# Window scores turned on TensorE through PSUM, in-place final affine, and a reordered last chunk without filler matmuls

A Trainium2 kernel in raw Bass, reviewed for correctness before it was run.

## The reference

~~~python
import numpy as np
import jax
import jax.numpy as jnp
def _softmax(x, axis=-1):
    return jax.nn.softmax(x, axis=axis)
def _gelu(x):
    return jax.nn.gelu(x, approximate=True)
def _silu(x):
    return jax.nn.silu(x)
def _sigmoid(x):
    return jax.nn.sigmoid(x)
def _layernorm(x, axis=-1, eps=1e-05):
    m = jnp.mean(x, axis=axis, keepdims=True)
    v = jnp.var(x, axis=axis, keepdims=True)
    return (x - m) / jnp.sqrt(v + eps)
def _scatter_add(tgt, idx, src, axis=0):
    return tgt.at[idx].add(src)
def _segment_sum(src, seg, n):
    return jax.ops.segment_sum(src, seg, n)
kernel_name = 'mk_gnn_preln_d1_gnn_r8_646952'
def setup_inputs(seed: int=0):
    np.random.seed(seed)
    _w = jnp.asarray
    def _rec_inputs():
        import jax
        import jax.numpy as jnp
        _gk = jax.random.key(seed)
        x = -0.000202 + 1 * jax.random.normal(jax.random.fold_in(_gk, 1), (12500, 64), jnp.float32)
        src = jax.random.randint(jax.random.fold_in(_gk, 2), (200000,), 0, 12500, jnp.int32)
        dst = jax.random.randint(jax.random.fold_in(_gk, 3), (200000,), 0, 12500, jnp.int32)
        _o = jnp.argsort(dst, stable=True)
        src = src[_o]
        dst = dst[_o]
        edge_attr_64 = -8.16379e-05 + 0.999858 * jax.random.normal(jax.random.fold_in(_gk, 12), (200000, 64), jnp.float32)
        return (x, src, dst, edge_attr_64)
    x, src, dst, edge_attr_64 = _rec_inputs()
    def _L0_gnn_setup():
        import jax, jax.numpy as jnp
        import numpy as np
        N_NODES = 12500
        N_EDGES = 200000
        IN_SIZE = 64
        OUT_SIZE = 64
        N_HEADS = 2
        NEG_SLOPE = 0.2
        BN_EPS = 1e-05
        key = jax.random.key(seed)
        ks = jax.random.split(key, 8)
        atom = jax.random.normal(ks[0], (N_NODES, IN_SIZE), dtype=jnp.float32)
        bond = jax.random.normal(ks[1], (N_EDGES, IN_SIZE), dtype=jnp.float32)
        W = jax.random.normal(ks[2], (IN_SIZE, OUT_SIZE * N_HEADS), dtype=jnp.float32) * 0.1
        attn_l = jax.random.normal(ks[3], (N_HEADS, OUT_SIZE), dtype=jnp.float32) * 0.1
        attn_r = jax.random.normal(ks[4], (N_HEADS, OUT_SIZE), dtype=jnp.float32) * 0.1
        bn_gamma = jnp.ones((OUT_SIZE,), dtype=jnp.float32)
        bn_beta = jnp.zeros((OUT_SIZE,), dtype=jnp.float32)
        src = jax.random.randint(ks[5], (N_EDGES,), 0, N_NODES, dtype=jnp.int32)
        dst = jax.random.randint(ks[6], (N_EDGES,), 0, N_NODES, dtype=jnp.int32)
        return {'atom': atom, 'bond': bond, 'W': W, 'attn_l': attn_l, 'attn_r': attn_r, 'bn_gamma': bn_gamma, 'bn_beta': bn_beta, 'src': src, 'dst': dst}
    _L0_gnn_all = _L0_gnn_setup()
    _L0_gnn_in = {k: v for k, v in _L0_gnn_all.items() if k in ('W', 'attn_l', 'attn_r', 'bn_gamma', 'bn_beta')}
    del _L0_gnn_all
    return {'x': x, 'src': src, 'dst': dst, 'edge_attr_64': edge_attr_64, 'L0_gnn_W': _L0_gnn_in['W'], 'L0_gnn_attn_l': _L0_gnn_in['attn_l'], 'L0_gnn_attn_r': _L0_gnn_in['attn_r'], 'L0_gnn_bn_gamma': _L0_gnn_in['bn_gamma'], 'L0_gnn_bn_beta': _L0_gnn_in['bn_beta']}
def reference(x, src, dst, edge_attr_64, L0_gnn_W, L0_gnn_attn_l, L0_gnn_attn_r, L0_gnn_bn_gamma, L0_gnn_bn_beta):
    import jax
    import jax.numpy as jnp
    def _L0_gnn_ref(atom, bond, W, attn_l, attn_r, bn_gamma, bn_beta, src, dst):
        import jax, jax.numpy as jnp
        import numpy as np
        N_NODES = 12500
        N_EDGES = 200000
        IN_SIZE = 64
        OUT_SIZE = 64
        N_HEADS = 2
        NEG_SLOPE = 0.2
        BN_EPS = 1e-05
        N = atom.shape[0]
        H, D = attn_l.shape
        h_edge = ((atom[src] + bond) @ W).reshape(-1, H, D)
        h_node = (atom @ W).reshape(-1, H, D)
        el = jnp.einsum('ehd,hd->eh', h_edge, attn_l)
        er = jnp.einsum('nhd,hd->nh', h_node, attn_r)
        s = el + er[dst]
        s = jnp.where(s > 0, s, NEG_SLOPE * s)
        smax = jax.ops.segment_max(s, dst, num_segments=N)
        ex = jnp.exp(s - smax[dst])
        denom = jax.ops.segment_sum(ex, dst, num_segments=N)
        alpha = ex / denom[dst]
        ft = jax.ops.segment_sum(h_edge * alpha[..., None], dst, num_segments=N)
        h = ft.mean(axis=1)
        mu = h.mean(axis=0)
        var = h.var(axis=0)
        h = (h - mu) / jnp.sqrt(var + BN_EPS) * bn_gamma + bn_beta
        h = jax.nn.relu(h)
        return h
    h = jnp.maximum(_layernorm(x, axis=-1), 0.0)
    x = x + _L0_gnn_ref(h, edge_attr_64, L0_gnn_W, L0_gnn_attn_l, L0_gnn_attn_r, L0_gnn_bn_gamma, L0_gnn_bn_beta, src, dst)
    return x
_drawn_inputs = setup_inputs
def setup_inputs(seed=0):
    import zlib
    import numpy as np
    out = dict(_drawn_inputs(seed))
    spreads = {'L0_gnn_bn_gamma': (1.0, 0.2), 'L0_gnn_bn_beta': (0.0, 0.1)}
    factors = {}
    for name, (base, spread) in spreads.items():
        noise = np.random.default_rng([zlib.crc32(name.encode()), seed]).standard_normal(out[name].shape)
        drawn = base * np.exp(spread * noise) if base else spread * noise
        out[name] = jnp.asarray(drawn.astype(out[name].dtype))
    for name, factor in factors.items():
        out[name] = (out[name] * factor).astype(out[name].dtype)
    return out
~~~

## The kernel before

This version passed the check below.

Parts that the change does not touch are left out, as marked.

~~~python
import concourse.bass as bass
from concourse import mybir
from contextlib import ExitStack
N, E, F, H = 12500, 200000, 64, 2
P = 128
EPP = 2
GROUP = P * EPP
WIN = 32
CG = 16
CT = CG * EPP
NQ = 4
GQ, TQ = CG // NQ, CT // NQ
RAW = 2
CHUNK = CG * GROUP
NCH = -(-E // CHUNK)
NGR = -(-E // GROUP)
NGP = NCH * CG
RP = 112
RG = NGP // RP
assert RP * RG == NGP
FULL = E // GROUP
TAIL = E - FULL * GROUP
assert FULL + 1 == NGR
FH = F + H
NB4 = 4
EPAD = NGP * GROUP
NACC = N + WIN
NP_, NB = 125, 100
assert NP_ * NB == N
PS = (0, 112, 125)
EW_ROWS = 12512
F1 = F + 1
BIG = 1.0e37
NEG_SLOPE, LN_EPS, BN_EPS = 0.2, 1e-5, 1e-5
BP = 96
GT = 125
SROW = H + H * (F + 1)
assert E % GT == 0 and N % GT == 0
NR = 2
ZBL = NP_ * NR
NZ = N // ZBL
assert NZ * ZBL == N
LAG = 2
BN6 = 6
PRE = NZ - 6
SP_TILES = range(4, NCH - 1, 2)
ACT_TILES = range(5, NCH - 1, 2)
SP_PARTS = (0, 64, 128)
ACT_PARTS = (0, 48, 64, 112, 128)
BATCH = 16
ZIN = NZ - 1
def z_upto(c):
    return max(0, min(c - LAG + 1 + 2 * (c == NCH - 1), ZIN))
def gnn_kernel(nc, x, src, dst, ea, w_l, gb_l, src_l, dst_l, dst_pad, dst_n, dst_r, base_l, base_q, ea_t, out):
    f32, i32, u8 = mybir.dt.float32, mybir.dt.int32, mybir.dt.uint8
    ALU, ACT, AX = mybir.AluOpType, mybir.ActivationFunctionType, mybir.AxisListType
    def view(ap, dims, off=0):
        return bass.AP(ap.tensor, ap.offset + off, [list(ap.ap[0])] + [list(d) for d in dims])
    with ExitStack() as ctx:
        def sb(name, shape, dt=f32):
            return ctx.enter_context(nc.sbuf_tensor(name, shape, dt))
        def sem(name):
            return ctx.enter_context(nc.semaphore(name))
        h_tab = nc.dram_tensor("h_tab", (N, FH), f32, kind="Internal").ap()
        er_tab = nc.dram_tensor("er_tab", ((EW_ROWS + WIN) * H,), f32, kind="Internal").ap()
        state_tab = nc.dram_tensor("state_tab", (N, SROW), f32, kind="Internal").ap()
        acc = sb("acc", [P, H, NACC])
        accf = acc[:, :, :].rearrange("p h n -> p (h n)")
        GS, ES, BS = CT * FH, CT * F1, CG // 2 * GROUP
        XR = GS + ES + BS
        work = sb("work", [P, XR + NZ * NR * F])
        assert XR <= NZ * NR * F and (NCH - 1) % 2 == 0
        gat = [view(work[:, :], [[CG * FH, EPP], [FH, CG], [1, FH]], i * XR) for i in range(2)]
        edge = [view(work[:, :], [[CG * F1, EPP], [F1, CG], [1, F1]], i * XR + GS) for i in range(2)]
        bt = [view(work[:, :], [[GROUP, CG // 2], [1, GROUP]], i * XR + GS + ES) for i in range(2)]
        xres = view(work[:, :], [[NR * F, NZ], [1, NR * F]], XR)
        zT = view(accf, [[NP_, NZ], [1, NP_]])
        zO = view(accf, [[NP_, NZ], [1, NP_]], NZ * NP_)
        assert 2 * NZ * NP_ <= H * NACC
        onehot = sb("onehot", [P, CT, WIN])
        scaled = sb("scaled", [P, CT, H, WIN])
        ohT_i = sb("ohT_i", [P, NB4, GROUP], i32)
        ohT = ohT_i[:, :, :].bitcast(f32)
        srcI = sb("srcI", [P, NCH, EPP, CG], i32)
        rel_i = sb("rel_i", [P, NCH, EPP, CG], i32)
        rel = rel_i[:, :, :, :].bitcast(f32)
        er_own = sb("er_own", [P, NCH, NB4, H])
        er_st = sb("er_st", [P, NB4, H, CG])
        own = sb("own", [P, NB4, CG])
        elh = sb("elh", [P, 2, EPP, H, CG])
        offs = sb("offs", [P, CG + P], i32)
        sp_tile = sb("sp_tile", [P, 2, FH])
        act_tile = sb("act_tile", [P, 2, FH])
        raw_mv = sb("raw_mv", [P, 2, EPP, CG])
        ident = sb("ident", [P, P])
        ones = sb("ones", [P, P])
        iota_i = sb("iota_i", [P, WIN], i32)
        part_i = sb("part_i", [P, 1], i32)
        part = sb("part", [P, 1])
# ... lines 100 to 121 left out
        TAILC, HEADC, CONNF, LINKF, CONNB, LINKB = range(6)
# ... lines 123 to 141 left out
        BOTH, MU, AVG, DEV, VAR, STD, SCALE, SHIFT = (slice(a, b) for a, b in ((0, 2), (2, 3), (3, 4), (4, 5), (5, 6), (6, 7),
# ... lines 143 to 145 left out
        GW = GROUP + 1
# ... lines 147 to 176 left out
        CLEAR = [(taken[0], H * NACC), (0, NB * F), (NB * F, 2 * NB * F), (2 * NB * F, taken[0])]
# ... lines 178 to 195 left out
        pt = [ctx.enter_context(nc.psum_tensor(f"pt{i}", [P, 512], f32)) for i in range(2)]
        p_s = ctx.enter_context(nc.psum_tensor("p_s", [P, 512], f32))
        p_m = ctx.enter_context(nc.psum_tensor("p_m", [P, 512], f32))
        p_r = ctx.enter_context(nc.psum_tensor("p_r", [P, 512], f32))
        p_q = ctx.enter_context(nc.psum_tensor("p_q", [P, 512], f32))
        po = [ctx.enter_context(nc.psum_tensor(f"po{i}", [P, 512], f32)) for i in range(2)]
        sT_ps = p_s[0:R2, 0:GROUP]
        p_e = p_m[:, 0:H * CT].rearrange("p (h j g) -> p h j g", h=H, j=EPP)
        fb_ps = p_m[0:F1, 64:64 + H]
        tgt = p_m[:, 128:128 + NCH * NB4]
        iota = p_m[:, 512 - WIN:512]
        sL = p_r[0:R2, 0:GROUP]
        row_ps = p_r[0:1, GROUP:GROUP + 6 * R2].rearrange("p (i r) -> p i r", i=6)
        cc_ps = p_r[0:R2, GROUP + 6 * R2:GROUP + 6 * R2 + 2]
        odd_ps = p_r[:, 0:1]
        ln_m, ln_r = p_r[:, 0:NB], p_r[:, NB:2 * NB]
        wb_ps = p_q[:, 0:H * F]
        far_m, far_r = (p_q[:, H * F + i * CT:H * F + (i + 1) * CT].rearrange("p (j g) -> p j g", j=EPP) for i in range(2))
        out_banks = [pt[0], pt[1], p_m, p_r, p_q, po[0], po[1]]
        QS = [(0, 24), (24, 48), (48, 72), (72, 100)]
        TURN = [(0, 2)] + [(b, b + 4) for b in range(2, NZ, 4)]
        assert TURN[-1][1] == NZ
        AFF = [(0, 2), (2, 6), (6, 10), (10, 18), (18, 26), (26, 38), (38, NZ)]
        OUT = [(0, 2), (2, 6), (6, 14), (14, 22), (22, 30), (30, 38), (38, 46), (46, NZ)]
# ... lines 220 to 229 left out
        drow_in = sem("drow_in")
        gat_in = [[sem(f"gat_in{q}_{k}") for k in range(NQ)] for q in range(2)]
        htab_in = sem("htab_in")
        ertab_in = sem("ertab_in")
        offs_in = sem("offs_in")
        offs_ok = sem("offs_ok")
        sp_rows_in = [sem(f"sp_rows_in{i}") for i in range(4)]
        act_rows_in = [sem(f"act_rows_in{i}") for i in range(4)]
        own_in = [sem(f"own_in{i}") for i in range(2)]
        xres_in = sem("xres_in")
        out_in = sem("out_in")
        const_ok = sem("const_ok")
        ident_ok = sem("ident_ok")
        ln_centred = sem("ln_centred")
        ln_squared = sem("ln_squared")
        ln_var = sem("ln_var")
# ... lines 246 to 340 left out
        SUMS = 2 * (NCH - 1) + len(sums_of(NCH - 1))
# ... lines 342 to 364 left out
        HT = [(i, min(i + 4, NB // EPP)) for i in range(0, NB // EPP, 4)]
        HT_OF = [[n for n, (i, _) in enumerate(HT) if b0 <= i * EPP < b1] for b0, b1 in QS]
# ... lines 367 to 371 left out
        ENG = mybir.EngineType
# ... lines 373 to 375 left out
        def _(sp):
            sp.dma_start(srcI[:, 0:RAW], src_l[:, 0:RAW]).then_inc(src0_in, 16)
            sp.dma_start(srcI[:, RAW:NCH], src_l[:, RAW:NCH]).then_inc(src_in, 16)
            sp.dma_start(drw_i[0:RP], bass.AP(dst_pad.tensor, 1, [[GROUP, RP], [RP * GROUP, RG], [1, GW]])).then_inc(drw_in, 16)
            def load_bond(c):
                if c >= 2:
                    sp.wait_ge(bond_turned, NQ * (c - 1))
                    sp.wait_ge(bond_scored, c - 1)
                sp.dma_start(bt[c % 2], ea_t[c]).then_inc(bt_in[c % 2], 16)
# ... lines 385 to 392 left out
            sp.dma_start(bases[:, :], base_l.rearrange("(p e) -> p e", p=1)).then_inc(bases_in, 16)
            sp.dma_start(base_b, bass.AP(base_l.tensor, 0, [[0, P], [1, NGP]])).then_inc(base_in, 16)
            for a in range(CG // NB4):
                sp.dma_start(base_4[a * WIN:(a + 1) * WIN].rearrange("p c b -> p (c b)"),
                             bass.AP(base_q.tensor, a * NCH * NB4, [[0, WIN], [1, NCH * NB4]])).then_inc(base_in, 16)
            sp.dma_start(rel_i[:, :], dst_l[:, :]).then_inc(dst_in, 16)
            load_dst(0)
            sp.dma_start(offs[0:NCH, 0:CG], base_l.rearrange("(c g) -> c g", g=CG)).then_inc(offs_in, 16)
            sp.dma_start(offs[0:NCH - 1, CG:CG + P],
                         bass.AP(src.tensor, CHUNK - P, [[CHUNK, NCH - 1], [1, P]])).then_inc(offs_in, 16)
            load_bond(1)
            sp.wait_ge(er_ok, 1)
            for p0, p1 in zip(PS, PS[1:]):
                sp.dma_start(er_tab[0:N * H].rearrange("(p b) -> p b", b=NB * H)[p0:p1],
                             er[p0:p1].rearrange("p b h -> p (b h)")).then_inc(ertab_in, 16)
            sp.dma_start(er_tab[N * H:(EW_ROWS + WIN) * H].rearrange("(p e) -> p e", p=1), zrow[:, :]).then_inc(ertab_in, 16)
            sp.wait_ge(hrow_ok, len(QS))
            for p0, p1 in zip(PS, PS[1:]):
                sp.dma_start(h_tab.rearrange("(p b) f -> p b f", b=NB)[p0:p1], hrow[p0:p1]).then_inc(htab_in, 16)
            def load_own(c):
                for g, n0 in enumerate(far_regs(c, 0, CG, N * H * 4, ENG.SP)):
                    a, b = g // NB4, g % NB4
                    sp.dma_start(er_own[a * WIN:(a + 1) * WIN, c, b, :].bitcast(u8),
                                 er_bytes[bass.ds(n0, WIN * H * 4)].rearrange("(n h) -> n h", n=WIN)).then_inc(own_in[c % 2], 16)
            def load_rows(n, part):
                if part == 0 and n >= 2:
                    sp.wait_ge(e_ok, NQ * (SP_TILES[n - 2] + 1))
                for p in range(SP_PARTS[part], SP_PARTS[part + 1], BATCH):
                    for i, r in enumerate(far_regs(SP_TILES[n], CG + p, CG + p + BATCH, (N - 1) * FH * 4, ENG.SP), p):
                        sp.dma_start(sp_tile[i:i + 1, n % 2, :].bitcast(u8),
                                     h_bytes[bass.ds(r, FH * 4)].rearrange("(o f) -> o f", o=1)).then_inc(sp_rows_in[n % 4], 16)
            sp.wait_ge(ertab_in, 48)
            sp.wait_ge(offs_ok, 1)
# ... lines 426 to 435 left out
            sp.wait_ge(sums_made, 2 * (NCH - 1))
            sp.wait_ge(elh_ok, NQ * NCH)
            for p0, p1 in zip(PS, PS[1:]):
                sp.dma_start(xres[p0:p1], x.rearrange("(p b r) f -> p b (r f)", p=NP_, r=NR)[p0:p1]).then_inc(xres_in, 16)
            sp.wait_ge(sums_added, SUMS)
            with if_flag(sp, ENG.SP):
                sp.wait_ge(q_init, 1)
                sp.dma_start(state_tab.rearrange("(p b) c -> p b c", p=GT), view(g_init, [[0, N // GT], [1, SROW]])
                             ).then_inc(q_cleared, 16)
                with sp.Fori(0, E // GT) as i:
                    sp.wait_ge(q_free, i + 1)
                    for t, sm, a in ((g_src, q_src, src), (g_dst, q_dst, dst)):
                        sp.dma_start(t, a[bass.ds(i * GT, GT)].rearrange("(p o) -> p o", o=1)).then_inc(sm, 16)
                    row = dst[bass.ds(i * GT, GT)]
                    sp.dma_start(g_row_i, row.rearrange("(o e) -> o e", o=1).broadcast_to([GT, GT])).then_inc(q_row, 16)
                    sp.dma_start(g_ea, ea[bass.ds(i * GT, GT), :]).then_inc(q_ea, 16)
                sp.wait_ge(q_free, E // GT + 1)
                with sp.Fori(0, N // GT) as b:
                    sp.wait_ge(q_state_turned, b + 1)
                    sp.dma_start(g_old, state_tab[bass.ds(b * GT, GT), :]).then_inc(q_state_in, 16)
            for i, (b0, b1) in enumerate(OUT):
                sp.wait_ge(y_ok, 1 + [t1 for _, t1 in TURN].index(b1))
# ... lines 458 to 461 left out
        def _(pool):
            nc.gpsimd.iota(part_i[:, :], [[1, 1]], base=0, channel_multiplier=1).then_inc(const_ok, 1)
            nc.gpsimd.memset(ident[:, :], 0.0).then_inc(const_ok, 1)
            nc.gpsimd.iota(iota_i[:, :], [[1, WIN]], base=0, channel_multiplier=0).then_inc(const_ok, 1)
            pool.wait_ge(const_ok, 3)
            nc.gpsimd.affine_select(out=ident[:, :], in_=ident[:, :], compare_op=ALU.not_equal, fill=1.0, base=0,
# ... lines 468 to 473 left out
            def gather(c, k):
                q = c % 2
                if c >= 2:
                    pool.wait_ge(e_ok, NQ * (c - 2) + k + 1)
                for j, g in tiles_of(c, k):
                    row = gat[q][:, j, g, 0:F] if c < RAW else gat[q][:, j, g, :]
# ... lines 480 to 489 left out
            for c in range(RAW, NCH):
                for k in range(NQ):
                    gather(c, k)
            pool.wait_ge(sums_added, SUMS)
            with if_flag(pool, ENG.Pool):
                def wait_for(producer, count):
# ... lines 496 to 517 left out
        def _(act):
# ... lines 519 to 569 left out
            for a, b in CLEAR[0:3]:
                nc.scalar.activation(accf[0:F1, a:b], view(zero1[0:F1, :], [[0, b - a]]), ACT.Copy).then_inc(acc_zeroed, 1)
            raw_squares(1)
            raw_roots(1)
# ... lines 574 to 576 left out
            for a, b in CLEAR[3:]:
                nc.scalar.activation(accf[0:F1, a:b], view(zero1[0:F1, :], [[0, b - a]]), ACT.Copy).then_inc(acc_zeroed, 1)
            def z_keep(b, turned, kept):
                act.wait_ge(turned, b + 1)
                nc.scalar.activation(zT[:, b, :], z_turned(b), ACT.Copy).then_inc(kept, 1)
            def load_rows(m, part):
                if not 0 <= m < len(ACT_TILES):
                    return
                if part == 0 and m >= 2:
                    act.wait_ge(e_ok, NQ * (ACT_TILES[m - 2] + 1))
                for p in range(ACT_PARTS[part], ACT_PARTS[part + 1], BATCH):
                    for i, r in enumerate(far_regs(ACT_TILES[m], CG + p, CG + p + BATCH, (N - 1) * FH * 4, ENG.Activation), p):
                        act.dma_start(act_tile[i:i + 1, m % 2, :].bitcast(u8),
                                      h_bytes[bass.ds(r, FH * 4)].rearrange("(o f) -> o f", o=1)).then_inc(act_rows_in[m % 4], 16)
            def chunk(c):
                if c == NCH - 1:
# ... lines 593 to 629 left out
            with act.Else():
                closing()
            act.wait_ge(bn_step, 2)
            nc.scalar.activation(col[:, STD], col[:, VAR], ACT.Sqrt, bias=eps1[:, :]).then_inc(bn_root, 1)
            act.wait_ge(bn_ok, 1)
            for b0, b1 in AFF:
                nc.scalar.activation(zO[:, b0:b1, :], view(accf, [[1, b1 - b0], [NZ, NP_]], b0), ACT.Identity, bias=col[:, SHIFT], scale=col[:, SCALE]).then_inc(z_normed, 1)
            for i, (b0, b1) in enumerate(OUT):
                act.wait_ge(y_ok, 1 + [t1 for _, t1 in TURN].index(b1))
                act.dma_start(y_rows[PS[1]:NP_, b0:b1], xres[PS[1]:NP_, b0:b1]).then_inc(out_in, 16)
        @block.tensor
        def _(pe):
            mm = nc.tensor.matmul
            def z_block(b, made, kept):
                before = [a for a in range(b) if z_bank(a) is z_bank(b)]
                if before:
                    pe.wait_ge(kept, before[-1] + 1)
                for r in range(NR):
                    for hd in range(H):
                        c0 = (r * H + hd) * F1
                        m = mm(z_bank(b)[0:NP_, c0:c0 + F1], view(acc[0:F1, hd, 0:1], [[NR, NP_]], b * ZBL + r),
                               wz[:, hd, :], start=True, stop=True)
                m.then_inc(made, 1)
            def z_turn(b, read, turned):
                pe.wait_ge(read, b + 1)
                nc.tensor.transpose(z_turned(b), zn[0:NP_, b % 2].rearrange("p r f -> p (r f)"), ident[0:NP_, 0:NP_]
                                    ).then_inc(turned, 1)
            def er_table():
                for n, (i0, i1) in enumerate(HT):
                    pe.wait_ge(h_ok, 1 + [n in ns for ns in HT_OF].index(True))
                    if n >= 2:
                        pe.wait_ge(hT_ok, n - 1)
                    for i in range(i0, i1):
                        m = nc.tensor.transpose(ht_bank(n)[:, i - i0, :],
                                                xln[0:NP_, EPP * i:EPP * (i + 1), :].rearrange("p b f -> p (b f)"),
                                                ident[0:NP_, 0:NP_])
                    m.then_inc(hT_made, 1)
                    if n:
                        er_of(n - 1)
                er_of(len(HT) - 1)
            def er_of(n):
                pe.wait_ge(hT_ok, n + 1)
                for i in range(*HT[n]):
                    m = mm(p_s[0:NP_, i * EPP * 2 * H:(i + 1) * EPP * 2 * H], hT(n)[:, i - HT[n][0], :], wlr2[:, :],
                           start=True, stop=True)
                m.then_inc(er_rounds, 1)
            def idle(n, bank):
                for _ in range(n):
                    mm(bank[:, 512 - F:512], ident[:, :], ident[:, 0:F], start=True, stop=True)
            pe.wait_ge(ident_ok, 1)
            pe.wait_ge(wr_ok, 1)
            for i in range(H):
                m = mm(wb_ps[:, i * F:(i + 1) * F], wB[:, i, :], ident[0:F, 0:F], start=True, stop=True)
            m.then_inc(wl_turned, 1)
            er_table()
            def turn(c, k):
                n = NQ * c + k
                if k == 0:
                    pe.wait_ge(bt_in[c % 2], 16 * (c // 2 + 1))
                if n >= 2:
                    pe.wait_ge(e_ok, n - 1)
                for j in range(EPP):
                    for i in range(2):
                        m = nc.tensor.transpose(pt[n % 2][:, (j * 2 + i) * P:(j * 2 + i + 1) * P],
                                                bt[c % 2][:, 2 * k + i, j * P:(j + 1) * P], ident[:, :])
                m.then_inc(bond_turned, 1)
            def bond_scores(c):
                if c:
                    pe.wait_ge(scores_ok, c)
                for i in range(CG // 2):
                    m = mm(sT_ps, wpair[:, i, :, :].rearrange("p h g -> p (h g)"), bt[c % 2][:, i, :],
                           start=(i == 0), stop=False, skip_group_check=True)
                m.then_inc(bond_scored, 1)
            def near_scores(c):
                pe.wait_ge(near_ok, c + 1)
                for b in range(NB4):
                    m = mm(sT_ps, er_st[:, b, :, :].rearrange("p h g -> p (h g)"), ohT[:, b, :], start=False, stop=False,
                           skip_group_check=True)
                m.then_inc(er_added, 1)
            def far_scores(c):
                pe.wait_ge(elh_ok, NQ * (c + 1))
                for j in range(EPP):
                    m = mm(sT_ps[:, j * P:(j + 1) * P], elh[:, c % 2, j, :, :].rearrange("p h g -> p (h g)"), ident[:, :],
                           start=False, stop=True, skip_group_check=True)
                m.then_inc(scores_made, 1)
            pe.wait_ge(hT_ok, len(HT))
# ... lines 716 to 719 left out
            turn(0, 2)
            turn(0, 3)
            pe.wait_ge(odd_ok, 1)
            mm(odd_ps, ones[0:RP, :], odd_n[0:RP, 0:1], start=True, stop=True).then_inc(odd_sum, 1)
            for k in range(NQ):
                turn(1, k)
            near_scores(0)
            def chunk(c):
                new_z = range(z_upto(c - 1), z_upto(c)) if c >= LAG else range(0)
                if c == NCH - 1:
                    pe.wait_ge(sums_added, 2 * c - 1)
                    idle(18, po[0])
                    pe.wait_ge(sums_added, 2 * c)
                    z_block(NZ - 4, z_made, zT_ok)
                    z_turn(NZ - 5, z_ok, zT_made)
                    idle(8, po[1])
                far_scores(c)
                for b in z_seen(c) if c < NCH - 1 else [NZ - 4]:
                    z_turn(b, z_ok, zT_made)
                if c == NCH - 1:
                    pe.wait_ge(e_ok, NQ * c + NQ - 1)
                    z_block(NZ - 3, z_made, zT_ok)
                    idle(6, po[1])
                if RAW <= c + 1 < NCH:
                    turn(c + 1, 0)
                if c < NCH - 1:
                    for b in new_z:
                        pe.wait_ge(sums_added, 2 * c)
                        z_block(b, z_made, zT_ok)
                pe.wait_ge(scans_ok, c + 1)
                mm(row_ps, ones[0:R2, 0:1], ends[:, :, :].rearrange("p i r -> p (i r)"), start=True, stop=True
                   ).then_inc(ends_turned, 1)
                if c == NCH - 1:
                    z_block(NZ - 2, z_made, zT_ok)
                if RAW <= c + 1 < NCH:
                    turn(c + 1, 1)
                if c + 1 < NCH:
                    bond_scores(c + 1)
                pe.wait_ge(carry_ok, c + 1)
                for i, t in enumerate((cin, cout)):
                    m = mm(cc_ps[:, i:i + 1], t[:, :, :].rearrange("p h g -> p (h g)"), ones[0:1, 0:1],
                           start=True, stop=True)
                m.then_inc(carry_turned, 1)
                pe.wait_ge(open_exp, c + 1)
                mm(fb_ps, ones[0:1, 0:F1], fexp[:, :], start=True, stop=True).then_inc(open_all, 1)
                if c == NCH - 1:
                    idle(9, po[1])
                pe.wait_ge(p_ok, c + 1)
                for j in range(EPP):
                    m = nc.tensor.transpose(p_e[:, :, j, :], pT[:, j * P:(j + 1) * P], ident[0:R2, 0:R2])
                m.then_inc(p_turned, 1)
                if RAW <= c + 1 < NCH:
                    turn(c + 1, 2)
                if c == NCH - 1:
                    z_turn(NZ - 3, z_ok, zT_made)
                    pe.wait_ge(zT_ok, NZ - 3)
                pe.wait_ge(e_ok, NQ * (c + 1))
                for i, (g0, g1) in enumerate(sums_of(c)):
                    if g0 == 0 or c == NCH - 1:
                        pe.wait_ge(scaled_ok, c + 1 + i)
                    if c and g0 % 8 == 0:
                        pe.wait_ge(sums_added, 2 * (c - 1) + g0 // 8 + 1)
                    for g in range(g0, g1):
                        bank, w0 = sum_home(c, g)
                        for j in range(EPP):
                            m = mm(bank[0:F1, w0:w0 + H * WIN], edge[c % 2][:, j, g, :],
                                   scaled[:, j * CG + g, :, :].rearrange("p h w -> p (h w)"),
                                   start=(j == 0), stop=(j == EPP - 1))
                    m.then_inc(sums_made, 1)
                if RAW <= c + 1 < NCH:
                    turn(c + 1, 3)
                if c + 1 < NCH:
                    near_scores(c + 1)
            def closing():
                chunk(NCH - 1)
                pe.wait_ge(sums_added, SUMS - 2)
                idle(8, po[1])
                pe.wait_ge(sums_added, SUMS)
                z_block(NZ - 1, z_made, zT_ok)
                z_turn(NZ - 2, z_ok, zT_made)
                idle(7, po[1])
                z_turn(NZ - 1, z_ok, zT_made)
                idle(7, po[1])
            for c in range(NCH - 1):
                chunk(c)
            with if_flag(pe, ENG.PE):
                closing()
                with pe.Fori(0, E // GT) as i:
                    pe.wait_ge(q_diag, i + 1)
                    mm(p_s[0:GT, 0:H * GT], ones[0:GT, 0:GT], g_diag.rearrange("p h e -> p (h e)"),
                       start=True, stop=True).then_inc(q_scores, 1)
                    pe.wait_ge(q_terms, i + 1)
                    mm(p_m[0:GT, 0:H * F1], g_same, g_u.rearrange("p h f -> p (h f)"),
                       start=True, stop=True).then_inc(q_sum, 1)
                pe.sem_inc(q_state_turned, 1)
                with pe.Fori(0, N // GT) as b:
                    pe.wait_ge(q_state_in, b * 16 + 16)
                    pe.wait_ge(q_state_ok, b + 1)
                    for hd in range(H):
                        m = mm(p_r[0:F1, hd * GT:(hd + 1) * GT], g_old[:, H + hd * F1:H + (hd + 1) * F1],
                               ident[0:GT, 0:GT], start=True, stop=True)
                    m.then_inc(q_state_turned, 1)
                pe.wait_ge(q_done, 1)
                for b in range(NZ):
                    z_block(b, r_made, r_kept)
                    z_turn(b, r_ok, r_turned)
            with pe.Else():
                closing()
            pe.wait_ge(bn_step, 1)
            mm(p_s[:, 0:2], fold[:, 0, :], col[:, BOTH], start=True, stop=True)
            mm(p_s[:, 2:3], fold[:, 1, :], col[:, 0:1], start=True, stop=True).then_inc(bn_sum, 1)
            idle(14, po[1])
            for n, (b0, b1) in enumerate(TURN):
                pe.wait_ge(z_normed, 1 + [b0 < a1 for _, a1 in AFF].index(True))
                if n >= len(out_banks):
                    pe.wait_ge(y_ok, n - len(out_banks) + 1)
                for b in range(b0, b1):
                    m = nc.tensor.transpose(out_banks[n % len(out_banks)][0:NP_, (b - b0) * NR * F:(b - b0 + 1) * NR * F],
                                            zO[:, b, :], ident[:, :])
                m.then_inc(z_back, 1)
        @block.vector
        def _(dve):
            v = nc.vector
            done = [v_steps, 0]
            def step(ins):
# ... lines 845 to 867 left out
            def rows_of(c, k):
# ... lines 869 to 872 left out
                return [(gat[q][:, 0:1, g0:g1, :], slice(0, 1), g0, g1),
                        (gat[q][:, 1:2, g0:g1 - 1, :], slice(1, 2), g0, g1 - 1),
                        (tile[:, n % 2:n % 2 + 1, :].unsqueeze(1), slice(1, 2), g1 - 1, g1)]
            def make_e(c, k):
                q = c % 2
                dve.wait_ge(gat_in[q][k], 16 * gathers_upto(c, k))
# ... lines 879 to 886 left out
                copied.then_inc(elh_ok, 1)
                dve.wait_ge(bond_turned, NQ * c + k + 1)
                turned = pt[k % 2][:, :].rearrange("p (j g f) -> p j g f", j=EPP, g=GQ)
                for rows_h, js, g0, g1 in rows_of(c, k):
# ... lines 891 to 967 left out
            step(v.tensor_copy(part[:, :], part_i[:, :]))
            dve.wait_ge(base_in, 16 * (1 + CG // NB4))
            for a in range(CG // NB4):
                w = slice(a * WIN, (a + 1) * WIN)
# ... lines 972 to 992 left out
            def penalties(c):
# ... lines 994 to 1005 left out
                for i, end in ((CONNF, pen[:, 0:1]), (LINKF, link[:, 0:1]), (CONNB, pen[:, GROUP:GROUP + 1]),
                               (LINKB, link[:, 1:2])):
                    (also if i != LINKB else step)(v.tensor_scalar(ends[:, i, :], ident[0:R2, 0:R2], end, None, ALU.mult))
            def make_onehot(c):
                step(v.tensor_tensor(onehot[:, :, :], view(iota, [[0, CT], [1, WIN]]),
                                     view(rel[:, c], [[1, CT], [0, WIN]]), ALU.is_equal))
            def make_near(c):
                dve.wait_ge(near_in, 16 * (c + 1))
                also(v.tensor_tensor(ohT, ohT_i[:, :, :], view(tgt[:, c * NB4:(c + 1) * NB4], [[1, NB4], [0, GROUP]]),
                                     ALU.is_equal))
                dve.wait_ge(own_in[c % 2], 16 * CG * (c // 2 + 1))
                v.tensor_tensor(er_st[:, :, :, :], view(er_own[:, c], [[H, NB4], [1, H], [0, CG]]),
                                view(own[:, :, :], [[CG, NB4], [0, H], [1, CG]]), ALU.mult).then_inc(near_ok, 1)
            dve.wait_ge(offs_in, 32)
            also(v.tensor_scalar(offs[0:NCH - 1, CG:CG + P], offs[0:NCH - 1, CG:CG + P], float(FH * 4), None, ALU.mult))
            step(v.tensor_scalar(offs[0:NCH, 0:CG], offs[0:NCH, 0:CG], float(N), float(H * 4), ALU.min, ALU.mult))
            signal(offs_ok)
            dve.wait_ge(odd_sum, 1)
# ... lines 1024 to 1046 left out
            step(v.tensor_tensor(fold[:, 1, :], ident[:, :], fold[:, 0, :], ALU.subtract))
            def z_block(b, made, read, turned):
                z = z_bank(b)[0:NP_, :]
                n, zb = zw[0:NP_], zn[0:NP_, b % 2]
                dve.wait_ge(made, b + 1)
                step(v.tensor_scalar(rden[0:NP_], view(z, [[H * F1, NR], [F1, H]], F), 1e-30, float(H), ALU.max, ALU.mult))
                step(v.reciprocal(rden[0:NP_], rden[0:NP_]))
# ... lines 1054 to 1057 left out
                v.tensor_tensor(zb, n[:, :, 0, :], n[:, :, 1, :], ALU.add).then_inc(read, 1)
            def z_stat(b, kept):
                dve.wait_ge(kept, b + 1)
                at = b * BN6 + (3 if b >= PRE else 0)
                also(v.bn_stats(stats[:, at:at + BN6], zT[:, b, :]))
# ... lines 1063 to 1065 left out
                also(v.tensor_copy(pre[:, 1:2], raw_stats[:, 0:1]))
                also(v.tensor_scalar(pre[:, 2:3], raw_stats[:, 1:2], float(PRE * NP_), None, ALU.mult))
            last_base = []
            def chunk(c):
                last = c == NCH - 1
                if last:
                    make_onehot(c)
                    base = last_base
                    make_e(c, NQ - 2)
                    z_block(NZ - 4, z_made, z_ok, zT_made)
                    make_e(c, NQ - 1)
                else:
                    if c >= RAW:
                        make_e(c, NQ - 1)
                    for b in z_seen(c):
                        z_block(b, z_made, z_ok, zT_made)
                    make_onehot(c)
                    base = base_regs(c, 0, 4)
                dve.wait_ge(scores_ok, c + 1)
# ... lines 1085 to 1126 left out
                if last:
                    for g0, g1 in sums_of(c):
                        for j in range(EPP):
                            t0, n = j * CG + g0, g1 - g0
                            part_ok = v.tensor_tensor(scaled[:, t0:t0 + n, :, :], view(onehot[:, t0:t0 + n, :], [[WIN, n], [0, H], [1, WIN]]),
                                                      view(p_m[:, t0:t0 + 1], [[1, n], [CT, H], [0, WIN]]), ALU.mult)
                        part_ok.then_inc(scaled_ok, 1)
                    z_stat(NZ - 4, zT_ok)
                    z_stat(NZ - 3, zT_ok)
                else:
                    v.tensor_tensor(scaled[:, :, :, :], view(onehot[:, :, :], [[WIN, CT], [0, H], [1, WIN]]),
                                    view(p_m[:, 0:H * CT], [[1, CT], [CT, H], [0, WIN]]), ALU.mult).then_inc(scaled_ok, 1)
                    base += base_regs(c, 8, CG)
                if c + 1 < NCH:
                    make_near(c + 1)
                if c == NCH - 2:
                    z_block(NZ - 5, z_made, z_ok, zT_made)
                for b in z_seen(c) if not last else []:
                    z_stat(b, zT_ok)
                if RAW <= c + 1 < NCH:
                    make_e(c + 1, 1)
                if c + 1 < NCH:
                    penalties(c + 1)
                if c == 0:
                    dve.wait_ge(acc_zeroed, len(CLEAR))
                dve.wait_ge(open_all, c + 1)
                at = acc[0:F1, :, bass.ds(base[0], 1)]
                if c:
                    dve.wait_ge(sums_added, 2 * c)
                also(v.tensor_tensor(at, at, fb_ps.unsqueeze(2), ALU.mult))
                for i, (g0, g1) in enumerate(sums_of(c)):
                    dve.wait_ge(sums_made, 2 * c + i + 1)
                    for g in range(g0, g1):
# ... lines 1160 to 1163 left out
                        if i and g == g0:
                            added.wait_op(sums_added, 2 * c + i, "sem-ge")
                        else:
                            added.wait_op(done[0], done[1], "sem-ge")
                        if g + 1 < g1:
                            also(added)
                        else:
                            added.then_inc(sums_added, 1)
                    if g1 == 8 and RAW <= c + 1 < NCH - 1:
                        make_e(c + 1, 2)
# ... lines 1174 to 1186 left out
            with if_flag(dve, ENG.DVE):
# ... lines 1188 to 1237 left out
                signal(q_state_ok)
                dve.wait_ge(zT_ok, NZ)
                with dve.Fori(0, N // GT) as b:
                    dve.wait_ge(q_state_turned, b + 2)
# ... lines 1242 to 1256 left out
            dve.wait_ge(done[0], done[1])
            v.bn_aggr(col[:, BOTH], stats[:, PRE * BN6:NZ * BN6 + 3]).then_inc(bn_step, 1)
            dve.wait_ge(bn_sum, 1)
            step(v.tensor_copy(col[:, 2:5], p_s[:, 0:3]))
            v.scalar_tensor_tensor(col[:, VAR], col[:, DEV], col[:, DEV], col[:, AVG], ALU.mult, ALU.add).then_inc(bn_step, 1)
            step(v.tensor_scalar(col[:, MU], col[:, MU], -1.0, None, ALU.mult))
            dve.wait_ge(bn_root, 1)
            step(v.reciprocal(col[:, SCALE], col[:, STD]))
            step(v.tensor_tensor(col[:, SCALE], col[:, SCALE], gb[:, 0:1], ALU.mult))
            v.scalar_tensor_tensor(col[:, SHIFT], col[:, SCALE], col[:, MU], gb[:, 1:2], ALU.mult, ALU.add).then_inc(bn_ok, 1)
            dve.wait_ge(xres_in, 32)
            for n, (b0, b1) in enumerate(TURN):
# ... lines 1269 to 1272 left out
_INS = ["x", "src", "dst", "edge_attr_64"]
def kernel(**inputs):
# ... lines 1275 to 1303 left out
    for name, given in [(n, inputs[n]) for n in _INS] + list(lay.items()):
        a = _np.ascontiguousarray(given)
        arrays[f"in_{name}"] = a
        args.append(nc.dram_tensor(f"in_{name}", a.shape, _mybir.dt.from_np(a.dtype), kind="ExternalInput").ap())
    args.append(nc.dram_tensor("out_0", (N, F), _mybir.dt.float32, kind="ExternalOutput").ap())
# ... lines 1309 to 1312 left out
~~~

## The change

The scattered load of each group's 32 destination scores, 8 bytes per partition, becomes one contiguous 256-byte row per group in a small double-buffered tile. TensorE turns those rows into the per-partition layout in a spare strip of a PSUM bank. The final batch-norm affine is done in place in the transposed node table, so its second copy disappears. In the last chunk the filler matmuls go, one z block is split around waits, and VectorE's one-hot and edge work moves earlier.

~~~diff
--- before.py
+++ after.py
@@ -74,18 +74,16 @@
         edge = [view(work[:, :], [[CG * F1, EPP], [F1, CG], [1, F1]], i * XR + GS) for i in range(2)]
         bt = [view(work[:, :], [[GROUP, CG // 2], [1, GROUP]], i * XR + GS + ES) for i in range(2)]
         xres = view(work[:, :], [[NR * F, NZ], [1, NR * F]], XR)
         zT = view(accf, [[NP_, NZ], [1, NP_]])
-        zO = view(accf, [[NP_, NZ], [1, NP_]], NZ * NP_)
-        assert 2 * NZ * NP_ <= H * NACC
         onehot = sb("onehot", [P, CT, WIN])
         scaled = sb("scaled", [P, CT, H, WIN])
         ohT_i = sb("ohT_i", [P, NB4, GROUP], i32)
         ohT = ohT_i[:, :, :].bitcast(f32)
         srcI = sb("srcI", [P, NCH, EPP, CG], i32)
         rel_i = sb("rel_i", [P, NCH, EPP, CG], i32)
         rel = rel_i[:, :, :, :].bitcast(f32)
-        er_own = sb("er_own", [P, NCH, NB4, H])
+        er_run = sb("er_run", [CG, 2, WIN, H])
         er_st = sb("er_st", [P, NB4, H, CG])
         own = sb("own", [P, NB4, CG])
         elh = sb("elh", [P, 2, EPP, H, CG])
         offs = sb("offs", [P, CG + P], i32)
@@ -206,8 +204,9 @@
         iota = p_m[:, 512 - WIN:512]
         sL = p_r[0:R2, 0:GROUP]
         row_ps = p_r[0:1, GROUP:GROUP + 6 * R2].rearrange("p (i r) -> p i r", i=6)
         cc_ps = p_r[0:R2, GROUP + 6 * R2:GROUP + 6 * R2 + 2]
+        own_ps = p_r[:, 512 - H * NB4:512].rearrange("p (h b) -> p h b", h=H)
         odd_ps = p_r[:, 0:1]
         ln_m, ln_r = p_r[:, 0:NB], p_r[:, NB:2 * NB]
         wb_ps = p_q[:, 0:H * F]
         far_m, far_r = (p_q[:, H * F + i * CT:H * F + (i + 1) * CT].rearrange("p (j g) -> p j g", j=EPP) for i in range(2))
@@ -235,8 +234,9 @@
         offs_ok = sem("offs_ok")
         sp_rows_in = [sem(f"sp_rows_in{i}") for i in range(4)]
         act_rows_in = [sem(f"act_rows_in{i}") for i in range(4)]
         own_in = [sem(f"own_in{i}") for i in range(2)]
+        own_turned = sem("own_turned")
         xres_in = sem("xres_in")
         out_in = sem("out_in")
         const_ok = sem("const_ok")
         ident_ok = sem("ident_ok")
@@ -409,12 +409,13 @@
             sp.wait_ge(hrow_ok, len(QS))
             for p0, p1 in zip(PS, PS[1:]):
                 sp.dma_start(h_tab.rearrange("(p b) f -> p b f", b=NB)[p0:p1], hrow[p0:p1]).then_inc(htab_in, 16)
             def load_own(c):
+                if c >= 2:
+                    sp.wait_ge(own_turned, c - 1)
                 for g, n0 in enumerate(far_regs(c, 0, CG, N * H * 4, ENG.SP)):
-                    a, b = g // NB4, g % NB4
-                    sp.dma_start(er_own[a * WIN:(a + 1) * WIN, c, b, :].bitcast(u8),
-                                 er_bytes[bass.ds(n0, WIN * H * 4)].rearrange("(n h) -> n h", n=WIN)).then_inc(own_in[c % 2], 16)
+                    sp.dma_start(er_run[g:g + 1, c % 2, :, :].rearrange("o n h -> o (n h)").bitcast(u8),
+                                 er_bytes[bass.ds(n0, WIN * H * 4)].rearrange("(o n) -> o n", o=1)).then_inc(own_in[c % 2], 16)
             def load_rows(n, part):
                 if part == 0 and n >= 2:
                     sp.wait_ge(e_ok, NQ * (SP_TILES[n - 2] + 1))
                 for p in range(SP_PARTS[part], SP_PARTS[part + 1], BATCH):
@@ -632,25 +633,27 @@
             act.wait_ge(bn_step, 2)
             nc.scalar.activation(col[:, STD], col[:, VAR], ACT.Sqrt, bias=eps1[:, :]).then_inc(bn_root, 1)
             act.wait_ge(bn_ok, 1)
             for b0, b1 in AFF:
-                nc.scalar.activation(zO[:, b0:b1, :], view(accf, [[1, b1 - b0], [NZ, NP_]], b0), ACT.Identity, bias=col[:, SHIFT], scale=col[:, SCALE]).then_inc(z_normed, 1)
+                part_z = view(accf, [[NZ, NP_], [1, b1 - b0]], b0)
+                nc.scalar.activation(part_z, part_z, ACT.Identity, bias=col[:, SHIFT], scale=col[:, SCALE]).then_inc(z_normed, 1)
             for i, (b0, b1) in enumerate(OUT):
                 act.wait_ge(y_ok, 1 + [t1 for _, t1 in TURN].index(b1))
                 act.dma_start(y_rows[PS[1]:NP_, b0:b1], xres[PS[1]:NP_, b0:b1]).then_inc(out_in, 16)
         @block.tensor
         def _(pe):
             mm = nc.tensor.matmul
-            def z_block(b, made, kept):
+            def z_block(b, made, kept, rows=range(NR)):
                 before = [a for a in range(b) if z_bank(a) is z_bank(b)]
-                if before:
+                if before and rows[0] == 0:
                     pe.wait_ge(kept, before[-1] + 1)
-                for r in range(NR):
+                for r in rows:
                     for hd in range(H):
                         c0 = (r * H + hd) * F1
                         m = mm(z_bank(b)[0:NP_, c0:c0 + F1], view(acc[0:F1, hd, 0:1], [[NR, NP_]], b * ZBL + r),
                                wz[:, hd, :], start=True, stop=True)
-                m.then_inc(made, 1)
+                if rows[-1] == NR - 1:
+                    m.then_inc(made, 1)
             def z_turn(b, read, turned):
                 pe.wait_ge(read, b + 1)
                 nc.tensor.transpose(z_turned(b), zn[0:NP_, b % 2].rearrange("p r f -> p (r f)"), ident[0:NP_, 0:NP_]
                                     ).then_inc(turned, 1)
@@ -672,11 +675,8 @@
                 for i in range(*HT[n]):
                     m = mm(p_s[0:NP_, i * EPP * 2 * H:(i + 1) * EPP * 2 * H], hT(n)[:, i - HT[n][0], :], wlr2[:, :],
                            start=True, stop=True)
                 m.then_inc(er_rounds, 1)
-            def idle(n, bank):
-                for _ in range(n):
-                    mm(bank[:, 512 - F:512], ident[:, :], ident[:, 0:F], start=True, stop=True)
             pe.wait_ge(ident_ok, 1)
             pe.wait_ge(wr_ok, 1)
             for i in range(H):
                 m = mm(wb_ps[:, i * F:(i + 1) * F], wB[:, i, :], ident[0:F, 0:F], start=True, stop=True)
@@ -699,8 +699,15 @@
                 for i in range(CG // 2):
                     m = mm(sT_ps, wpair[:, i, :, :].rearrange("p h g -> p (h g)"), bt[c % 2][:, i, :],
                            start=(i == 0), stop=False, skip_group_check=True)
                 m.then_inc(bond_scored, 1)
+            def own_turn(c):
+                pe.wait_ge(own_in[c % 2], 16 * CG * (c // 2 + 1))
+                for a in range(CG // NB4):
+                    for hd in range(H):
+                        m = mm(own_ps[a * WIN:(a + 1) * WIN, hd, :], er_run[:, c % 2, :, hd], ident[0:CG, a * NB4:(a + 1) * NB4],
+                               start=True, stop=True)
+                m.then_inc(own_turned, 1)
             def near_scores(c):
                 pe.wait_ge(near_ok, c + 1)
                 for b in range(NB4):
                     m = mm(sT_ps, er_st[:, b, :, :].rearrange("p h g -> p (h g)"), ohT[:, b, :], start=False, stop=False,
@@ -722,36 +729,35 @@
             pe.wait_ge(odd_ok, 1)
             mm(odd_ps, ones[0:RP, :], odd_n[0:RP, 0:1], start=True, stop=True).then_inc(odd_sum, 1)
             for k in range(NQ):
                 turn(1, k)
+            own_turn(0)
             near_scores(0)
             def chunk(c):
                 new_z = range(z_upto(c - 1), z_upto(c)) if c >= LAG else range(0)
                 if c == NCH - 1:
-                    pe.wait_ge(sums_added, 2 * c - 1)
-                    idle(18, po[0])
                     pe.wait_ge(sums_added, 2 * c)
                     z_block(NZ - 4, z_made, zT_ok)
                     z_turn(NZ - 5, z_ok, zT_made)
-                    idle(8, po[1])
                 far_scores(c)
                 for b in z_seen(c) if c < NCH - 1 else [NZ - 4]:
                     z_turn(b, z_ok, zT_made)
                 if c == NCH - 1:
                     pe.wait_ge(e_ok, NQ * c + NQ - 1)
                     z_block(NZ - 3, z_made, zT_ok)
-                    idle(6, po[1])
                 if RAW <= c + 1 < NCH:
                     turn(c + 1, 0)
                 if c < NCH - 1:
                     for b in new_z:
                         pe.wait_ge(sums_added, 2 * c)
                         z_block(b, z_made, zT_ok)
                 pe.wait_ge(scans_ok, c + 1)
+                if c + 1 < NCH:
+                    own_turn(c + 1)
                 mm(row_ps, ones[0:R2, 0:1], ends[:, :, :].rearrange("p i r -> p (i r)"), start=True, stop=True
                    ).then_inc(ends_turned, 1)
                 if c == NCH - 1:
-                    z_block(NZ - 2, z_made, zT_ok)
+                    z_block(NZ - 2, z_made, zT_ok, [0])
                 if RAW <= c + 1 < NCH:
                     turn(c + 1, 1)
                 if c + 1 < NCH:
                     bond_scores(c + 1)
@@ -762,9 +768,9 @@
                 m.then_inc(carry_turned, 1)
                 pe.wait_ge(open_exp, c + 1)
                 mm(fb_ps, ones[0:1, 0:F1], fexp[:, :], start=True, stop=True).then_inc(open_all, 1)
                 if c == NCH - 1:
-                    idle(9, po[1])
+                    z_block(NZ - 2, z_made, zT_ok, [1])
                 pe.wait_ge(p_ok, c + 1)
                 for j in range(EPP):
                     m = nc.tensor.transpose(p_e[:, :, j, :], pT[:, j * P:(j + 1) * P], ident[0:R2, 0:R2])
                 m.then_inc(p_turned, 1)
@@ -791,16 +797,12 @@
                 if c + 1 < NCH:
                     near_scores(c + 1)
             def closing():
                 chunk(NCH - 1)
-                pe.wait_ge(sums_added, SUMS - 2)
-                idle(8, po[1])
                 pe.wait_ge(sums_added, SUMS)
                 z_block(NZ - 1, z_made, zT_ok)
                 z_turn(NZ - 2, z_ok, zT_made)
-                idle(7, po[1])
                 z_turn(NZ - 1, z_ok, zT_made)
-                idle(7, po[1])
             for c in range(NCH - 1):
                 chunk(c)
             with if_flag(pe, ENG.PE):
                 closing()
@@ -827,16 +829,15 @@
                 closing()
             pe.wait_ge(bn_step, 1)
             mm(p_s[:, 0:2], fold[:, 0, :], col[:, BOTH], start=True, stop=True)
             mm(p_s[:, 2:3], fold[:, 1, :], col[:, 0:1], start=True, stop=True).then_inc(bn_sum, 1)
-            idle(14, po[1])
             for n, (b0, b1) in enumerate(TURN):
                 pe.wait_ge(z_normed, 1 + [b0 < a1 for _, a1 in AFF].index(True))
                 if n >= len(out_banks):
                     pe.wait_ge(y_ok, n - len(out_banks) + 1)
                 for b in range(b0, b1):
                     m = nc.tensor.transpose(out_banks[n % len(out_banks)][0:NP_, (b - b0) * NR * F:(b - b0 + 1) * NR * F],
-                                            zO[:, b, :], ident[:, :])
+                                            view(accf, [[NZ, NP_]], b), ident[:, :])
                 m.then_inc(z_back, 1)
         @block.vector
         def _(dve):
             v = nc.vector
@@ -1012,10 +1013,10 @@
             def make_near(c):
                 dve.wait_ge(near_in, 16 * (c + 1))
                 also(v.tensor_tensor(ohT, ohT_i[:, :, :], view(tgt[:, c * NB4:(c + 1) * NB4], [[1, NB4], [0, GROUP]]),
                                      ALU.is_equal))
-                dve.wait_ge(own_in[c % 2], 16 * CG * (c // 2 + 1))
-                v.tensor_tensor(er_st[:, :, :, :], view(er_own[:, c], [[H, NB4], [1, H], [0, CG]]),
+                dve.wait_ge(own_turned, c + 1)
+                v.tensor_tensor(er_st[:, :, :, :], view(own_ps, [[1, NB4], [NB4, H], [0, CG]]),
                                 view(own[:, :, :], [[CG, NB4], [0, H], [1, CG]]), ALU.mult).then_inc(near_ok, 1)
             dve.wait_ge(offs_in, 32)
             also(v.tensor_scalar(offs[0:NCH - 1, CG:CG + P], offs[0:NCH - 1, CG:CG + P], float(FH * 4), None, ALU.mult))
             step(v.tensor_scalar(offs[0:NCH, 0:CG], offs[0:NCH, 0:CG], float(N), float(H * 4), ALU.min, ALU.mult))
@@ -1068,13 +1069,12 @@
             last_base = []
             def chunk(c):
                 last = c == NCH - 1
                 if last:
-                    make_onehot(c)
                     base = last_base
                     make_e(c, NQ - 2)
+                    make_e(c, NQ - 1)
                     z_block(NZ - 4, z_made, z_ok, zT_made)
-                    make_e(c, NQ - 1)
                 else:
                     if c >= RAW:
                         make_e(c, NQ - 1)
                     for b in z_seen(c):
@@ -1139,8 +1139,9 @@
                     base += base_regs(c, 8, CG)
                 if c + 1 < NCH:
                     make_near(c + 1)
                 if c == NCH - 2:
+                    make_onehot(c + 1)
                     z_block(NZ - 5, z_made, z_ok, zT_made)
                 for b in z_seen(c) if not last else []:
                     z_stat(b, zT_ok)
                 if RAW <= c + 1 < NCH:
~~~

## The check

The check is the build for the chip, then a run in the instruction-level simulator with its race detector on. The run must end, and the outputs must be finite and agree with the reference within bounds. The ways it can end:

A. it passes
B. a data race: two accesses to the same memory (SBUF, PSUM or DRAM) that nothing orders, a PSUM bank conflict among them
C. a semaphore race: a wait that different increments can meet, or an increment or clear that is not ordered with a wait and can change what the wait sees
D. deadlock or hang: instructions wait on each other for ever, whether the build finds the cycle, the simulator stops, or the run times out
E. NaN or inf turns up in an output or on the way
F. wrong values: finite, but they differ from the reference by more than the check allows
G. a read of memory that was never written or still holds another tile's data, or an access out of bounds
H. the build refuses the kernel: no space, an operand or instruction that the hardware rules do not allow, or a check of the builder such as low-precision accumulation
I. the chip stops the program with an error

## The review, before the run

**Layout of the new path.** `own_turn` computes out[w, b] = sum over g of er_run[g, w, hd] · ident[g, 4a+b]. So `own_ps[32a+w, hd, b]` = er_run[4a+b, w, hd], which is what `er_own[32a+w, c, b, hd]` held with g = 4a+b. The view `[[1, NB4], [NB4, H], [0, CG]]` walks (b, h, g) over (h b) storage and is correct. The zeros of `ident` meet only finite data: offsets are clipped to N, and N+32 = 12532 stays within the 12544 rows that `zrow` completes.

**`er_run` reuse.** Slot c%2 is read by `own_turn(c-2)`, and `load_own(c)` waits `own_turned >= c-1`, the exact count. Each chunk adds 16·16 = 256 to `own_in[c % 2]`, and PE waits 256·(c//2+1). The next load on that semaphore follows the turn that waited, so increments cannot mix.

**Bank p_r.** `own_ps` is columns 504–511. `sL` is 0–255, and `row_ps` and `cc_ps` follow from 256. With `R2` = H·CG = 32 (its definition is not shown) they end at 450, so there is no overlap.
- PE writes the strip after `scans_ok` and before the old `row_ps` matmul. In quadrant 0 it inherits that matmul's ordering. Quadrants 1–3 have no visible user inside the chunk loop.
- VectorE reads it in `make_near(c+1)`, after `p_turned`, when PE has finished `cc_ps`.
- The next PE write follows `near_scores(c+1)`, which waits for `near_ok` from that very read. VectorE's next `sL` write follows `far_scores(c+1)`, later still.
- Every matmul has start and stop set, so no open accumulation loses its bits (the Trainium skill's PSUM page: a start clears bits, not data).

**Deadlock in the loop.** PE now waits for own rows in mid-chunk. The SP waits that could sit in front of `load_own(c+1)` include bond reuse, `e_ok`, and probably `er_added` for the unseen `load_dst`. `load_bond(c+1)` waits only for turns and scores of earlier chunks, and any of them satisfied only after `make_near(c+1)` would already have hung the old kernel, where `make_near(c+1)` itself waited for these rows.

**Prologue.** `own_turn(0)` sits after `turn(1,3)`, which needs `e_ok >= 6`. VectorE must therefore run `make_e(1,0)` and `make_e(1,1)` before `make_near(0)`. Those lines are hidden. It is the natural order, because the raw chunks cover the table round trip. The same order places the `odd_ps` read in p_r before the turn.

**Last chunk.** `z_block(NZ-2)` waits for its bank only with row 0 and signals only with row 1, so `z_made` still gets one increment. Row 1 now follows `open_exp`. This hangs only if VectorE consumes that block before the carry and open steps, which are hidden. `make_e(c,3)` needs `turn(c,3)`, issued in the previous chunk. The removed `sums_added` waits are covered by the stronger waits that follow.

**Early `make_onehot`.** It overwrites `onehot` soon after `scaled` read it, with no wait between. This is a write after a read on one in-order engine, not a stale read. Its p_m read comes after `p_turned`, as `make_near`'s does.

**In-place affine.** Flat j = 125b+p holds nodes 2j and 2j+1, and the access n·50+b selects rows 100n+2b+r, as before. Input and output use the same pattern, and `z_normed` counts are unchanged. PE reads bytes of finished parts while ScalarE writes disjoint, interleaved ones, which is clean under byte-exact tracking. All statistics precede `bn_ok`.

**Build.** The output slices start at partitions 0, 32, 64 and 96 with K=16 and M=32. The skill's TensorE page allows column tiles at all four. No visible matmul used a nonzero output start before, so the builder's inference for 96 is untested here. Storage shrinks: 1568 bytes per partition become 512.

Least trust: the output at partition 96 in `own_turn`, then the hidden VectorE order around `make_near(0)`.

A 0.61, B 0.09, C 0.02, D 0.11, E 0.01, F 0.02, G 0.02, H 0.11, I 0.01

Forecast: A.

## The result

The version failed with a data race.

~~~text
RaceCondition: Single-core race (core 0)
WRITE(onehot) without proper synchronization with prior op READ(onehot) which is DVE instruction #3329, but this WRITE is only synchronized with DVE instructions through #3327.
Prior Instruction I-42927 : DVE TensorTensor wait:S[sums_made]>=94 out=[dt.float32@scaled_set:[[2048, 128], [1, 2048]]] in=[dt.float32@onehot_set:[[1024, 128], [32, 32], [0, 2], [1, 32]], dt.float32@p_m_set:[[512, 128], [1, 32], [32, 2], [0, 32]]] op=AluOpType.mult  update:S[scaled_ok]++1
Current Instruction I-42949 : DVE TensorTensor out=[dt.float32@onehot_set:[[1024, 128], [1, 1024]]] in=[dt.float32@p_m_set+480:[[512, 128], [0, 32], [1, 32]], dt.float32@rel_i_set+1536:[[1568, 128], [1, 32], [0, 32]]] op=AluOpType.is_equal  update:S[v_steps]++1
  Fil
~~~

## The repair

A later version passed the same check. Against the failing version:

~~~diff
--- before.py
+++ after.py
@@ -1134,18 +1134,19 @@
                     z_stat(NZ - 4, zT_ok)
                     z_stat(NZ - 3, zT_ok)
                 else:
                     v.tensor_tensor(scaled[:, :, :, :], view(onehot[:, :, :], [[WIN, CT], [0, H], [1, WIN]]),
                                     view(p_m[:, 0:H * CT], [[1, CT], [CT, H], [0, WIN]]), ALU.mult).then_inc(scaled_ok, 1)
                     base += base_regs(c, 8, CG)
                 if c + 1 < NCH:
                     make_near(c + 1)
                 if c == NCH - 2:
+                    dve.wait_ge(scaled_ok, c + 1)
                     make_onehot(c + 1)
                     z_block(NZ - 5, z_made, z_ok, zT_made)
                 for b in z_seen(c) if not last else []:
                     z_stat(b, zT_ok)
                 if RAW <= c + 1 < NCH:
                     make_e(c + 1, 1)
                 if c + 1 < NCH:
                     penalties(c + 1)
                 if c == 0:
~~~

## Why

**The fault.** The change moves the last chunk's one-hot build into the chunk before it:

`if c == NCH - 2:`
`make_onehot(c + 1)`

NCH is 49, so this runs in chunk 47 and builds the one-hot for chunk 48. The message agrees. The current instruction reads `rel_i_set+1536`, which is 48·32. The prior one carries `wait:S[sums_made]>=94`, which is 2·47.

There is one `onehot` buffer. In chunk 47 the `scaled` multiply reads it and signals only `scaled_ok`. VectorE then runs `make_near(48)`, and then `make_onehot(48)` overwrites all 1024 elements per partition. For the write to be ordered, VectorE must have waited on something that implies the multiply completed. The visible candidates on that path are these (the body of `base_regs` is left out):

- `dve.wait_ge(near_in, 16 * (c + 1))` in `make_near` is a DMA semaphore. Nothing visible makes that load follow `scaled_ok`.
- `dve.wait_ge(own_turned, c + 1)` is raised by PE's `own_turn(48)`. PE issues that after `scans_ok` and before it reaches `pe.wait_ge(scaled_ok, c + 1 + i)` in the same chunk, so it says nothing about this multiply.
- The printed current instruction carries no wait.

VectorE is therefore known to be synchronised only through #3327, while the reader is #3329. For these two VectorE instructions the checker does not take issue order as proof that the read has completed, and it reports a write after a read.

**Why the old place was ordered.** `make_onehot(48)` stood at the head of chunk 48. By then VectorE had passed the chunk-47 waits `dve.wait_ge(sums_made, 2 * c + i + 1)`. PE raises `sums_made` only after its own wait on `scaled_ok`, so completion of the multiply followed through PE. Chunks 0 to 47 still build at the head of their own chunk, and from chunk 1 on that chain holds. Only the moved call lost it.

**The repair.** One line is added: `dve.wait_ge(scaled_ok, c + 1)`. With c = 47 it waits for 48. `scaled_ok` rises once in each of chunks 0 to 47, and the further increments of the last chunk come later. So 48 means exactly that the chunk-47 multiply has completed.

The wait sits directly before the overwriting instruction. VectorE waits there for an instruction it has already issued, so the line adds no cycle of waits. It supplies the missing order between the two accesses, so it is a cure and not a mute.

That line is the whole repair, and the later version passed the same check. The rest of the change therefore stands as written: `own_turn` with its output at partition 96, the `er_run` slots, the in-place affine, the split `z_block`, the reordered `make_e` calls and the removed `idle` calls.

**Not settled.** The message does not say which instruction #3327 is. The bodies of `step` and `also` are left out above. What the early one-hot gains in time, and what the added wait costs, was not shown. Leaving `make_onehot` at the head of the last chunk would also restore the old order (not run).

## On a chip

Nothing shown settles whether this write after a read would do harm on a chip. The Trainium skill's VectorE page says the drain between VectorE instructions is not a data-visibility fence, but the stale data it measured were reads after writes. In the code two VectorE instructions of `make_near` stand between the read and the overwrite, so an actual overlap looks unlikely, though nothing in the code excludes it.

## The review in hindsight

The review found the place and even stated the missing order: "It overwrites `onehot` soon after `scaled` read it, with no wait between." It then closed the suspicion with "This is a write after a read on one in-order engine, not a stale read," gave B 0.09 and chose A. So it named the cause and picked another letter.

What it assumed without checking is that issue order on VectorE orders a read against a later write. The kernel's own style is a reason to doubt it, though it does not settle the write-after-read case. It counts its own VectorE completions and waits on them, as in `dve.wait_ge(done[0], done[1])` and `added.wait_op(done[0], done[1], "sem-ge")`.

Asking what ordered the old call would also have shown the gap. It stood behind `sums_made`, and PE raises that only after `scaled_ok`. At the new place the nearest wait on PE is `own_turned`, and PE signals it before it waits on `scaled_ok` in that chunk. That one comparison of PE's order with VectorE's shows that the chain through PE is broken.

The checks on `own_turn`, bank p_r, the counts of `own_in` and the in-place affine were borne out by the later pass. The place named for least trust, the output at partition 96, passed the check as written.

## What to carry to other kernels

When an instruction is moved earlier, list the waits it used to stand behind and check which of them ordered the reuse of the buffer it writes; such an order may run through another engine and be lost without any wait line being deleted. Under this race detector a write after a read between two VectorE instructions needs a wait that implies the reader's completion, as across engines, or an explicit drain between them. If the reader already signals a semaphore, a wait on that count directly before the overwrite can supply the order; check that the count cannot be reached without that reader, and that every other reader of the buffer is covered too.
